# A change to a kernel

A Trainium2 kernel in raw Bass. Each change is traced through the code before it is run; then its result is given, and at the end why.

## The inputs

The reference program's inputs, by name, type and shape:

~~~text
x: float32 [1, 128, 256, 256]
L0_conv_x2d: float32 [1, 256, 256, 128]
L0_conv_norm_w: float32 [256]
L0_conv_norm_b: float32 [256]
L0_conv_qkv_w: float32 [768, 256]
L0_conv_x2d_w: float32 [8, 128]
L0_conv_gate_w: float32 [256, 256]
L0_conv_gate_b: float32 [256]
L0_conv_final_w: float32 [256, 256]
L0_conv_final_b: float32 [256]
L1_conv_w_in: float32 [768, 256]
L1_conv_b_in: float32 [768]
L1_conv_w_out: float32 [256, 256]
L1_conv_b_out: float32 [256]
~~~

## The kernel

This version passes the check below. Parts that the changes do not touch are left out, as marked.

~~~python
from contextlib import ExitStack
import numpy as np
import concourse.bass as bass
from concourse import mybir
F32 = mybir.dt.float32
F32R = mybir.dt.float32r
ALU = mybir.AluOpType
ACT = mybir.ActivationFunctionType
P = 128
ROWS, TOK, CH = 128, 256, 256
CB = CH // P
TB = TOK // P
GROUP = CH // 32
EPS = 1e-5
H0, D0 = 8, 32
HG = H0 * D0 // P
HPG = P // D0
PAIRS0 = H0 // 2
PAIR = 128
H1, D1 = 4, 64
HP = H1 // 2
BAND = 16
HALO = 32
WIN = P + HALO
SPAN = slice(P - HALO, P - HALO + 2 * WIN)
FAR = 1.0e30
HIGH, LOW = 0, 1
PRODUCTS = ((HIGH, HIGH), (LOW, HIGH), (HIGH, LOW))
UNROLL = 4
XSLOTS = 4
XCHUNK = 1024
QUAD = 32
JCHUNK = 2 * P // QUAD
class Row:
    def __init__(self, loop, base):
        self.loop, self.base = loop, base
    def __add__(self, n):
        return Row(self.loop, self.base + n)
    @property
    def exists(self):
        return self.loop is not None or 0 <= self.base < ROWS
    def times(self, per, plus=0, of=1):
        fixed = per * (self.base // of) + plus
        return fixed if self.loop is None else self.loop * (per * UNROLL // of) + fixed
    def tokens(self):
        return bass.ds(self.times(TOK), TOK)
def wait(eng, sem, value):
    if isinstance(value, int):
        if value > 0:
            eng.wait_ge(sem, value)
    else:
        eng.wait_ge(sem, value)
def over_rows(eng, before, after, body):
    for m in range(-before, UNROLL):
        body(Row(None, m))
    with eng.bass.Fori(0, ROWS // UNROLL - 2, engines=[eng.engine], hint_back_edge=True) as i:
        for k in range(UNROLL):
            body(Row(i, UNROLL + k))
    for m in range(ROWS - UNROLL, ROWS + after):
        body(Row(None, m))
def over_chunks(eng, count, body):
    body(lambda per, fixed: fixed, True)
    with eng.Fori(0, count // 2 - 2) as i:
        body(lambda per, fixed: i * per + (per + fixed), True)
    body(lambda per, fixed: (count // 2 - 1) * per + fixed, False)
def conv_preact_kernel(nc, xT, x_nat, pairT, w0_d, wf0_d, pair_w, vec0, w1_d, wf1_d, vec1, bv1, ident_d, group_d, band_d, x1T, outT):
    x_v = xT.rearrange("(c p) t -> p c t", p=P)
    x_tok_v = x_nat.rearrange("(b p) c -> p b c", p=P)
    x1_v = x1T.rearrange("(c p) t -> p c t", p=P)
    out_v = outT.rearrange("(c p) t -> p c t", p=P)
    with ExitStack() as ctx:
        def sb(name, shape, dt=F32):
            return ctx.enter_context(nc.sbuf_tensor(name, shape, dt))
        def sem(name):
            return ctx.enter_context(nc.semaphore(name))
        ident = sb("ident", [P, P])
        group_mean = sb("group_mean", [P, P])
        band = sb("band", [P, TB, WIN])
        w0 = sb("w0", [P, 2, CB, 4 * CH], F32R)
        wf0 = sb("wf0", [P, 2, CB, CH], F32R)
        pairw_sb = sb("pairw_sb", [P, QUAD])
        vec0_sb = sb("vec0_sb", [P, 4, CB])
        w1 = sb("w1", [P, 2, CB, 3 * CH], F32R)
        wf1 = sb("wf1", [P, 2, CB, CH], F32R)
        vec1_sb = sb("vec1_sb", [P, 3, CB])
        bv1_sb = sb("bv1_sb", [P, CH])
        minus_half = sb("minus_half", [P, CB])
        half_gate_b = sb("half_gate_b", [P, CB])
        b_q1 = sb("b_q1", [P, CB])
        gstat0 = sb("gstat0", [P, CB, ROWS * TOK // 512, 6])
        gstat1 = sb("gstat1", [P, CB, ROWS, 6])
        ch_mv = sb("ch_mv", [P, CB, 2])
# ... lines 93 to 104 left out
        neg_bias = sb("neg_bias", [P, TB, H0, TOK])
        x_sb = sb("x_sb", [P, XSLOTS, CB, TOK])
        x_tok = sb("x_tok", [P, 2, TB, CH])
        g_tok = sb("g_tok", [P, 2, TB, CH])
        g_sb = g_tok[:].rearrange("p r b c -> p r (b c)").rearrange("p r (c t) -> p r c t", c=CB)
        ln_st = sb("ln_st", [P, TB, 6])
        ln_mv = sb("ln_mv", [P, TB, 2])
        ln_var = sb("ln_var", [P, TB])
        ln_rstd = sb("ln_rstd", [P, TB])
        xn = sb("xn", [P, TB, CH])
        xnT = sb("xnT", [P, CB, TOK])
        src = sb("src", [P, 2, 2, CB, TOK], F32R)
        nqT = sb("nqT", [P, 2, 2, CB, TOK], F32R)
        kT = sb("kT", [P, 2, 2, CB, TOK], F32R)
        v_sb = sb("v_sb", [P, 4, TB, CH])
        gate = sb("gate", [P, 2, HG, TOK])
        prob = sb("prob", [P, H0, TB, TOK])
        row_min = sb("row_min", [P, H0, TB])
        row_sum = sb("row_sum", [P, H0, TB])
        row_inv = sb("row_inv", [P, H0, TB])
        probT = sb("probT", [P, HG, HPG, TB, TOK])
        att_sum = sb("att_sum", [P, HG, TOK])
        att = sb("att", [P, 2, HG, TOK], F32R)
        y_sb = sb("y_sb", [P, 2, CB, TOK])
        prob1 = prob[:].rearrange("p (r g a) b t -> p r g a b t", r=2, a=2)
        row_min1 = sb("row_min1", [P, 2, HP, 2, TB])
        row_sum1 = sb("row_sum1", [P, 2, HP, 2, TB])
        row_inv1 = sb("row_inv1", [P, 2, HP, 2, TB])
        probT1 = probT[:, :, 0:2].rearrange("p s a b t -> p s a (b t)")[:, :, :, 0:2 * WIN]
        stage = prob[:].rearrange("p h b t -> p (h b t)")
        sizes = (4 * CH, CH, 3 * CH)
        starts = (0, CB * 4 * CH, CB * 5 * CH)
        w0_in, wf0_in, w1_in = (stage[:, s0:s0 + CB * n].rearrange("p (c n) -> p c n", c=CB)
                                for s0, n in zip(starts, sizes))
        wf1_in = probT[:].rearrange("p s a b t -> p (s a b t)")[:, 0:CB * CH].rearrange("p (c n) -> p c n", c=CB)
        score = ctx.enter_context(nc.psum_tensor("score", [P, 4, TB, TOK], F32))
        turn = ctx.enter_context(nc.psum_tensor("turn", [P, 2 * TOK], F32))
        mix = ctx.enter_context(nc.psum_tensor("mix", [P, 2, TOK], F32))
        work = ctx.enter_context(nc.psum_tensor("work", [P, 2, 2, TOK], F32))
        consts_in = sem("consts_in")
# ... lines 145 to 184 left out
        k_done = [sem(f"k_done{n}") for n in range(2)]
        v_done = [sem(f"v_done{n}") for n in range(2)]
        gate_done = sem("gate_done")
        y_done = [sem(f"y_done{n}") for n in range(2)]
        y_stats = sem("y_stats")
        score_done = [sem(f"score_done{n}") for n in range(2)]
        min_done = [sem(f"min_done{n}") for n in range(2)]
        exp_done = [sem(f"exp_done{n}") for n in range(2)]
        inv_done = [sem(f"inv_done{n}") for n in range(2)]
        norm_done = [sem(f"norm_done{n}") for n in range(2)]
        turn_ps = [[sem(f"turn_ps{n}_{a}") for a in range(2)] for n in range(2)]
        turn_done = [[sem(f"turn_done{n}_{a}") for a in range(2)] for n in range(2)]
        mix_ps = [sem(f"mix_ps{n}") for n in range(2)]
        att_done = [sem(f"att_done{n}") for n in range(2)]
        prob1_clear = sem("prob1_clear")
        y_out = [[sem(f"y_out{n}_{s}") for s in range(2)] for n in range(2)]
        NXC = ROWS * TOK // XCHUNK
        XSTATS = CB * XCHUNK // 512
        NJC = TOK // JCHUNK
        pool_passed, act_passed, dve_passed, sp_passed, pe_passed = (
            sem(f"{e}_passed") for e in ("pool", "act", "dve", "sp", "pe"))
        def apart(eng, passed):
            eng.sem_inc(passed, 1)
        everything = slice(0, CH)
        weights = ((w0, w0_in, ((everything, -1.0), (slice(CH, 4 * CH), 1.0))),
                   (wf0, wf0_in, ((everything, 0.5),)),
                   (w1, w1_in, ((everything, -float(D1) ** -0.5), (slice(CH, 3 * CH), 1.0))),
                   (wf1, wf1_in, ((everything, 1.0),)))
        block = ctx.enter_context(nc.Block())
        @block.sync
        def _(sp):
            sp.wait_ge(pairw_clear, 1)
            for to, of in ((w0_in, w0_d), (wf0_in, wf0_d), (w1_in, w1_d), (wf1_in, wf1_d), (ident[:], ident_d),
                           (group_mean[:], group_d), (band[:], band_d), (pairw_sb[:, 0:H0], pair_w), (vec0_sb[:], vec0),
                           (vec1_sb[:], vec1)):
                sp.dma_start(to, of).then_inc(consts_in, 16)
            sp.dma_start(bv1_sb[:], bv1.broadcast_to([P, CH])).then_inc(consts_in, 16)
            def chunks(plus, more):
                for b in range(2):
                    wait(sp, x_chunk_used, plus(2 * XSTATS, XSTATS * (b - 1)))
                    apart(sp, sp_passed)
                    sp.dma_start(x_chunk[:, b], x_v[:, :, bass.ds(plus(2 * XCHUNK, b * XCHUNK), XCHUNK)]
                                 ).then_inc(x_chunk_in[b], 16)
            over_chunks(sp, NXC, chunks)
            def rows(n, of, to):
                def body(m):
                    if (m + -1).exists:
                        wait(sp, y_done[n], m.times(CB))
                        apart(sp, sp_passed)
                        sp.dma_start(to[:, :, (m + -1).tokens()], y_sb[:, (m.base - 1) % 2]
                                     ).then_inc(y_out[n][(m.base - 1) % 2], 16)
                    if (m + 3).exists and (m.loop is not None or m.base + 3 < ROWS):
                        slot = (m.base + 3) % XSLOTS
                        sp.dma_start(x_sb[:, slot], of[:, :, (m + 3).tokens()]).then_inc(x_in[n][slot], 16)
                        if n == 0:
                            wait(sp, g_done[0], (m + 3).times(1, -1))
                            apart(sp, sp_passed)
                            sp.dma_start(x_tok[:, (m.base + 3) % 2], x_tok_v[:, bass.ds((m + 3).times(TB), TB), :]
                                         ).then_inc(x_tok_in[(m.base + 3) % 2], 16)
                over_rows(sp, 3, 1, body)
                for s in range(2):
                    sp.wait_ge(y_out[n][s], 16 * ROWS // 2)
            rows(0, x_v, x1_v)
            rows(1, x1_v, out_v)
        @block.gpsimd
        def _(pool):
# ... lines 251 to 253 left out
            def power(n):
                pool.wait_ge(consts_set, 2)
                pool.wait_ge(gn_chain[n], 7)
                pool.tensor_tensor(gn_scale[n][:], gn_var[:], minus_half[:], ALU.pow).then_inc(gn_rstd[n], 1)
                pool.wait_ge(gn_ready[n], 1)
            power(0)
            pool.wait_ge(gn_row_done, 1)
            def body0(m):
                nxt, far = m + 1, m + 2
                def norms(r, g):
                    wait(pool, inv_done[0], r.times(PAIRS0, g + 1))
                    apart(pool, pool_passed)
                    for h in (2 * g, 2 * g + 1):
                        for ib in range(TB):
                            pool.tensor_scalar(prob[:, h, ib], prob[:, h, ib], row_inv[:, h, ib:ib + 1],
                                               1.0, ALU.mult, ALU.mult).then_inc(norm_done[0], 1)
                if m.exists:
                    norms(m, 1)
                if far.exists:
                    wait(pool, x_tok_in[m.base % 2], far.times(16, 16, of=2))
                    wait(pool, xn_done, m.times(TB, TB))
                    apart(pool, pool_passed)
                    g = g_tok[:, m.base % 2]
                    pool.tensor_tensor(g, x_tok[:, m.base % 2], gn_row[:, 0].unsqueeze(1).broadcast_to([P, TB, CH]),
                                       ALU.mult).then_inc(gn_scaled, 1)
                    wait(pool, gn_scaled, far.times(1, 1))
                    pool.tensor_tensor(g, g, gn_row[:, 1].unsqueeze(1).broadcast_to([P, TB, CH]), ALU.add
                                       ).then_inc(g_done[0], 1)
                if m.exists:
                    norms(m, 2)
                if far.exists:
                    wait(pool, ln_var_done, far.times(1, 1))
                    apart(pool, pool_passed)
                    pool.tensor_tensor(ln_rstd[:], ln_var[:], minus_half[:], ALU.pow).then_inc(ln_rstd_done, 1)
                if m.exists:
                    norms(m, 3)
                if nxt.exists:
                    norms(nxt, 0)
            over_rows(pool, 2, 0, body0)
            pool.wait_ge(turn_ps[0][1], PAIRS0 * ROWS)
            pool.memset(prob[:], 0.0).then_inc(prob1_clear, 1)
            power(1)
            def body1(m):
                far = m + 2
                def norms(r, g):
                    wait(pool, inv_done[1], r.times(HP, g + 1))
                    apart(pool, pool_passed)
                    for a in range(2):
                        for ib in range(TB):
                            w = prob1[:, r.base % 2, g, a, ib, ib * (TOK - WIN):ib * (TOK - WIN) + WIN]
                            pool.tensor_scalar(w, w, row_inv1[:, r.base % 2, g, a, ib:ib + 1], 1.0,
                                               ALU.mult, ALU.mult).then_inc(norm_done[1], 1)
                if m.exists:
                    norms(m, 0)
                if far.exists:
                    wait(pool, x_in[1][far.base % XSLOTS], far.times(16, 16, of=XSLOTS))
                    wait(pool, src_done[1], far.times(1, -1))
                    apart(pool, pool_passed)
                    for cb in range(CB):
                        ins = pool.tensor_scalar(g_sb[:, far.base % 2, cb], x_sb[:, far.base % XSLOTS, cb],
                                                 gn_scale[1][:, cb:cb + 1], gn_shift[1][:, cb:cb + 1],
                                                 ALU.mult, ALU.add)
                    ins.then_inc(g_done[1], 1)
                if m.exists:
                    norms(m, 1)
            over_rows(pool, 2, 0, body1)
        @block.tensor
        def _(pe):
            pe.wait_ge(consts_in, 16 * 11)
            def pair_bias(plus, more):
                for b in range(2):
                    wait(pe, pair_in[b], plus(16, 16))
                    wait(pe, bias_copied, plus(2, b - 1))
                    for n in range(P // QUAD):
                        ins = pe.matmul(score[n * QUAD:(n + 1) * QUAD, b].rearrange("p b t -> p (b t)"), pairw_sb[:],
                                        pair_chunk[:, b, 2 * n:2 * n + 2].rearrange("p j t -> p (j t)"),
                                        start=True, stop=True, skip_group_check=True)
                    ins.then_inc(bias_ps, 1)
                    wait(pe, bias_copied, plus(2, b + 1))
                    wait(pe, bias_done, plus(4, 2 * b - 2))
                    for n in range(2 * TB):
                        ins = pe.transpose(score[:, 2 + b, n // TB, n % TB * P:(n % TB + 1) * P],
                                           bias_rows[:, b, n * P:(n + 1) * P], ident[:])
                    ins.then_inc(bias_turned, 1)
            over_chunks(pe, NJC, pair_bias)
            def group_sums(n):
                pe.wait_ge(gn_chain[n], 2)
                pe.matmul(mix[:, 0, 0:CB], group_mean[:], ch_mv[:, :, 0], start=True, stop=True).then_inc(gn_ps[n], 1)
                pe.wait_ge(gn_chain[n], 6)
                pe.matmul(mix[:, 0, CB:2 * CB], group_mean[:], gn_sq[:], start=True, stop=True).then_inc(gn_ps[n], 1)
            group_sums(0)
            pe.wait_ge(gn_diag_set, 2 * CB)
            pe.matmul(turn[:], ones[:], gn_diag[:].rearrange("p n c q -> p (n c q)"), start=True, stop=True
                      ).then_inc(gn_row_ps, 1)
            pe.wait_ge(weights_set, sum(len(scales) for _, _, scales in weights))
            def project(out, w, cols, x):
                for cb in range(CB):
                    terms = [(kb, part) for kb in range(CB) for part in PRODUCTS]
                    for n, (kb, (of_w, of_x)) in enumerate(terms):
                        ins = pe.matmul(out[:, cb], w[:, of_w, kb, cols + cb * P:cols + (cb + 1) * P], x[:, of_x, kb],
                                        start=n == 0, stop=n == len(terms) - 1)
                return ins
            def project_tokens(out, w, cols, x):
                for tb in range(TB):
                    terms = [(kb, part) for kb in range(CB) for part in PRODUCTS]
                    for n, (kb, (of_w, of_x)) in enumerate(terms):
                        ins = pe.matmul(out[:, tb], x[:, of_x, kb, tb * P:(tb + 1) * P], w[:, of_w, kb, cols:cols + CH],
                                        start=n == 0, stop=n == len(terms) - 1)
                return ins
            def body0(m):
                last, nxt, far = m + -1, m + 1, m + 2
                x = src[:, nxt.base % 2]
                def scores(r, hg):
                    wait(pe, q_done[0], r.times(1, 1))
                    wait(pe, k_done[0], r.times(1, 1))
                    wait(pe, min_done[0], r.times(TB * H0, TB * HPG * hg))
                    for ib in range(TB):
                        for n, (of_q, of_k) in enumerate(PRODUCTS):
                            for h in range(HPG):
                                q = slice(h * D0, (h + 1) * D0)
                                ins = pe.matmul(score[:, h, ib], nqT[q, r.base % 2, of_q, hg, ib * P:(ib + 1) * P],
                                                kT[q, r.base % 2, of_k, hg], start=n == 0, stop=n == len(PRODUCTS) - 1)
                    ins.then_inc(score_done[0], 1)
                def turns(h):
                    wait(pe, norm_done[0], m.times(TB * H0, TB * (h + 1)))
                    if h % 2 == 0:
                        wait(pe, turn_done[0][1], m.times(PAIRS0, h // 2))
                    else:
                        wait(pe, turn_done[0][0], m.times(PAIRS0, h // 2 + 1))
                    for jb in range(TB):
                        for ib in range(TB):
                            ins = pe.transpose(turn[:, jb * TOK + ib * P:jb * TOK + (ib + 1) * P],
                                               prob[:, h, ib, jb * P:(jb + 1) * P], ident[:])
                    ins.then_inc(turn_ps[0][h % 2], 1)
                def mixes(r, hg):
                    wait(pe, v_done[0], r.times(1, 1))
                    wait(pe, att_sum_done, r.times(1, 0))
                    for a in range(2):
                        wait(pe, turn_done[0][a], r.times(PAIRS0, HPG // 2 * (hg + 1)))
                    for jb in range(TB):
                        for h in range(HPG):
                            c = (HPG * hg + h) * D0
                            ins = pe.matmul(mix[h * D0:(h + 1) * D0, hg], v_sb[:, r.base % 2, jb, c:c + D0],
                                            probT[:, hg, h, jb], start=jb == 0, stop=jb == TB - 1,
                                            skip_group_check=True)
                    ins.then_inc(mix_ps[0], 1)
                if m.exists:
                    scores(m, 1)
# ... lines 402 to 435 left out
                if far.exists:
                    wait(pe, xn_done, far.times(TB, TB))
                    wait(pe, v_done[0], nxt.times(1, 1))
                    for cb in range(CB):
                        for tb in range(TB):
                            ins = pe.transpose(work[:, 0, cb, tb * P:(tb + 1) * P],
                                               xn[:, tb, cb * P:(cb + 1) * P], ident[:])
                    ins.then_inc(t2_done, 1)
                if m.exists:
                    turns(6)
                if nxt.exists:
                    if last.exists:
                        wait(pe, y_done[0], last.times(CB, CB))
                    else:
                        wait(pe, k_done[0], nxt.times(1, 1))
                    project(work[:, 1], w0, 3 * CH, x).then_inc(gate_ps, 1)
                if m.exists:
                    turns(7)
            over_rows(pe, 2, 1, body0)
            group_sums(1)
            pe.wait_ge(y_done[0], CB * ROWS)
            pe.wait_ge(prob1_clear, 1)
            def body1(m):
                last, nxt = m + -1, m + 1
                x = src[:, nxt.base % 2]
                def scores(r, g):
                    wait(pe, q_done[1], r.times(HP, HP))
                    wait(pe, k_done[1], r.times(HP, HP))
                    wait(pe, min_done[1], r.times(4 * HP, 4 * (g + 1 - HP)))
                    for ib in range(TB):
                        j0 = ib * (TOK - WIN)
                        for n, (of_q, of_k) in enumerate(PRODUCTS):
                            for a in range(2):
                                q = slice(a * D1, (a + 1) * D1)
                                ins = pe.matmul(score[:, 2 * g + a, ib, 0:WIN],
                                                nqT[q, r.base % 2, of_q, g, ib * P:(ib + 1) * P],
                                                kT[q, r.base % 2, of_k, g, j0:j0 + WIN],
                                                start=n == 0, stop=n == len(PRODUCTS) - 1)
                                if ib == TB - 1 and n == len(PRODUCTS) - 1:
                                    ins.then_inc(score_done[1], 1)
                def turns(r, g, a):
                    wait(pe, norm_done[1], r.times(4 * HP, 4 * g + 2 * (a + 1)))
                    if a == 0:
                        wait(pe, turn_done[1][1], r.times(HP, g))
                    else:
                        wait(pe, turn_done[1][0], r.times(HP, g + 1))
                    apart(pe, pe_passed)
                    for n, (jb, ib) in enumerate(((1, 0), (1, 1), (0, 0), (0, 1))):
                        ins = pe.transpose(turn[:, n * P:(n + 1) * P], prob1[:, r.base % 2, g, a, ib, jb * P:(jb + 1) * P],
                                           ident[:])
                    ins.then_inc(turn_ps[1][a], 1)
                def mixes(r, g):
                    wait(pe, v_done[1], r.times(1, 1))
                    wait(pe, att_done[1], r.times(1, 0))
                    for a in range(2):
                        wait(pe, turn_done[1][a], r.times(HP, g + 1))
                    for jb in range(TB):
                        i0 = jb * (TOK - WIN)
                        for a in range(2):
                            c = (2 * g + a) * D1
                            ins = pe.matmul(mix[a * D1:(a + 1) * D1, g, i0:i0 + WIN], v_sb[:, r.base % 4, jb, c:c + D1],
                                            probT1[:, g, a, (1 - jb) * WIN:(2 - jb) * WIN], start=jb == 0, stop=jb == TB - 1,
                                            skip_group_check=True)
                    ins.then_inc(mix_ps[1], 1)
                if m.exists:
                    scores(m, 0)
                    scores(m, 1)
                if last.exists:
                    turns(last, 1, 0)
                if nxt.exists:
                    wait(pe, src_done[1], nxt.times(1, 1))
                    wait(pe, v_done[1], m.times(1, 1))
                    project(work[:, 0], w1, 0, x).then_inc(q_ps[1], 1)
                if last.exists:
                    turns(last, 1, 1)
                if nxt.exists:
                    wait(pe, y_done[1], m.times(CB, -CB))
                    project(work[:, 1], w1, CH, x).then_inc(k_ps[1], 1)
# ... lines 514 to 518 left out
                if nxt.exists:
                    wait(pe, q_done[1], nxt.times(HP, HP))
                    project_tokens(work[:, 0], w1, 2 * CH, x).then_inc(v_ps[1], 1)
                if m.exists:
                    turns(m, 0, 1)
                if last.exists:
                    wait(pe, att_done[1], last.times(1, 1))
                    if nxt.exists:
                        wait(pe, k_done[1], nxt.times(HP, HP))
                    else:
                        wait(pe, y_done[1], m.times(CB, -CB))
# ... lines 530 to 532 left out
        def _(act):
# ... lines 534 to 540 left out
            def pair_bias(plus, more):
                for b in range(2):
                    wait(act, bias_ps, plus(2, b + 1))
                    apart(act, act_passed)
                    if more:
                        act.dma_start(pair_chunk[:, b], pairT[:, bass.ds(plus(2 * JCHUNK, (b + 2) * JCHUNK), JCHUNK), :]
                                      ).then_inc(pair_in[b], 16)
                    wait(act, bias_turned, plus(2, b - 1))
                    act.activation(bias_rows[:, b], score[:, b].rearrange("p b t -> p (b t)"), ACT.Copy,
                                   scale=-float(D0) ** -0.5).then_inc(bias_copied, 1)
            over_chunks(act, NJC, pair_bias)
            def body0(m):
                last, nxt, far = m + -1, m + 1, m + 2
                def exps(r, h):
                    for ib in range(TB):
                        wait(act, min_done[0], r.times(TB * H0, TB * h + ib + 1))
                        act.activation(prob[:, h, ib], prob[:, h, ib], ACT.Exp, bias=row_min[:, h, ib:ib + 1],
                                       scale=-1.0, accum_out=row_sum[:, h, ib:ib + 1]).then_inc(exp_done[0], 1)
                def turn_copy(h):
                    wait(act, turn_ps[0][0], m.times(PAIRS0, h // 2 + 1))
                    wait(act, mix_ps[0], m.times(HG, h // HPG - 1))
                    act.copy(probT[:, h // HPG, h % HPG].rearrange("p b t -> p (b t)"), turn[:]).then_inc(turn_done[0][0], 1)
                if m.exists:
                    turn_copy(0)
                    exps(m, 4)
                    exps(m, 5)
                if nxt.exists:
                    wait(act, q_ps[0], nxt.times(1, 1))
                    act.copy(nqT[:, nxt.base % 2, HIGH], work[:, 0]).then_inc(q_high[0], 1)
                if last.exists:
                    wait(act, att_sum_done, last.times(1, 1))
                    wait(act, y_ps[0], last.times(1, 0))
                    act.copy(att[:, HIGH], att_sum[:]).then_inc(att_high[0], 1)
                if m.exists:
                    exps(m, 6)
                if nxt.exists:
                    wait(act, k_ps[0], nxt.times(1, 1))
                    act.copy(kT[:, nxt.base % 2, HIGH], work[:, 1]).then_inc(k_high[0], 1)
                if m.exists:
                    turn_copy(2)
                    exps(m, 7)
                if nxt.exists:
                    wait(act, v_ps[0], nxt.times(1, 1))
                    act.copy(v_sb[:, nxt.base % 2], work[:, 0]).then_inc(v_done[0], 1)
                if m.exists:
                    turn_copy(4)
# ... lines 587 to 596 left out
                                       ).then_inc(xnT_done, 1)
                if m.exists:
                    turn_copy(6)
                if nxt.exists:
                    exps(nxt, 3)
                    wait(act, gate_ps, nxt.times(1, 1))
                    wait(act, att_sum_done, nxt.times(1, -1))
                    for hg in range(HG):
                        act.activation(gate[:, nxt.base % 2, hg], work[:, 1, hg], ACT.Tanh, scale=0.5,
                                       bias=half_gate_b[:, hg:hg + 1]).then_inc(gate_done, 1)
            over_rows(act, 2, 1, body0)
            def body1(m):
                last, nxt = m + -1, m + 1
                def exps(g, a):
                    for ib in range(TB):
                        w = prob1[:, m.base % 2, g, a, ib, ib * (TOK - WIN):ib * (TOK - WIN) + WIN]
                        wait(act, min_done[1], m.times(4 * HP, 4 * g + 2 * a + ib + 1))
                        act.activation(w, w, ACT.Exp, bias=row_min1[:, m.base % 2, g, a, ib:ib + 1], scale=-1.0,
                                       accum_out=row_sum1[:, m.base % 2, g, a, ib:ib + 1]).then_inc(exp_done[1], 1)
                def turn_copy(r, g):
                    wait(act, turn_ps[1][0], r.times(HP, g + 1))
                    wait(act, mix_ps[1], r.times(HP, g + 1 - HP))
                    act.copy(probT1[:, g, 0], turn[:, SPAN]).then_inc(turn_done[1][0], 1)
                if m.exists:
                    exps(0, 0)
                if last.exists:
                    turn_copy(last, 1)
                if m.exists:
                    exps(0, 1)
                if nxt.exists:
                    wait(act, q_ps[1], nxt.times(1, 1))
                    for hp in range(HP):
                        act.activation(nqT[:, nxt.base % 2, HIGH, hp], work[:, 0, hp], ACT.Identity,
                                       bias=b_q1[:, hp:hp + 1]).then_inc(q_high[1], 1)
                if m.exists:
                    exps(1, 0)
                if nxt.exists:
                    wait(act, k_ps[1], nxt.times(1, 1))
                    for hp in range(HP):
                        act.activation(kT[:, nxt.base % 2, HIGH, hp], work[:, 1, hp], ACT.Identity,
                                       bias=vec1_sb[:, 1, hp:hp + 1]).then_inc(k_high[1], 1)
                if last.exists:
                    wait(act, mix_ps[1], last.times(HP, HP))
                    wait(act, y_ps[1], last.times(1, 0))
                    act.copy(att[:, HIGH], mix[:]).then_inc(att_high[1], 1)
                if m.exists:
                    turn_copy(m, 0)
                    exps(1, 1)
            over_rows(act, 1, 1, body1)
        @block.vector
        def _(dve):
            dve.wait_ge(consts_in, 16 * 11)
            dve.tensor_scalar(half_gate_b[:], vec0_sb[:, 2], 0.5, None, ALU.mult).then_inc(consts_set, 1)
            dve.tensor_scalar(b_q1[:], vec1_sb[:, 0], -float(D1) ** -0.5, None, ALU.mult)
            n = 0
            for w, w_in, scales in weights:
                for cols, scale in scales:
                    n += 1
                    dve.wait_ge(high_set, n)
                    dve.scalar_tensor_tensor(out=w[:, LOW, :, cols], in0=w_in[:, :, cols], scalar=scale,
                                             in1=w[:, HIGH, :, cols].bitcast(F32), op0=ALU.mult, op1=ALU.subtract
                                             ).then_inc(weights_set, 1)
            dve.wait_ge(consts_set, 2)
            def chunks(plus, more):
                for b in range(2):
                    wait(dve, x_chunk_in[b], plus(16, 16))
                    apart(dve, dve_passed)
                    for cb in range(CB):
                        for t in range(XCHUNK // 512):
# ... lines 666 to 668 left out
                    wait(dve, bias_turned, plus(2, b + 1))
                    apart(dve, dve_passed)
                    keys = bass.ds(plus(2 * JCHUNK, b * JCHUNK), JCHUNK)
                    for ib in range(TB):
# ... lines 673 to 676 left out
            def group_norm(n, stat):
                for cb in range(CB):
                    dve.bn_aggr(ch_mv[:, cb], stat[:, cb].rearrange("p n s -> p (n s)")).then_inc(gn_chain[n], 1)
                dve.wait_ge(gn_ps[n], 1)
                dve.tensor_copy(gn_mean[:], mix[:, 0, 0:CB]).then_inc(gn_chain[n], 1)
                dve.wait_ge(gn_chain[n], 3)
                dve.tensor_tensor(gn_dev[:], ch_mv[:, :, 0], gn_mean[:], ALU.subtract).then_inc(gn_chain[n], 1)
# ... lines 684 to 687 left out
                dve.wait_ge(gn_ps[n], 2)
                dve.tensor_scalar(gn_var[:], mix[:, 0, CB:2 * CB], EPS, None, ALU.add).then_inc(gn_chain[n], 1)
                dve.wait_ge(gn_rstd[n], 1)
                dve.scalar_tensor_tensor(out=gn_shift[n][:], in0=gn_mean[:], scalar=-1.0, in1=gn_scale[n][:],
# ... lines 692 to 695 left out
            for n, of in enumerate((gn_scale[0], gn_shift[0])):
                for cb in range(CB):
                    dve.tensor_scalar(gn_diag[:, n, cb], ident[:], of[:, cb:cb + 1], None, ALU.mult).then_inc(gn_diag_set, 1)
            dve.wait_ge(gn_row_ps, 1)
            dve.tensor_copy(gn_row[:].rearrange("p n c -> p (n c)"), turn[:]).then_inc(gn_row_done, 1)
            dve.wait_ge(bias_done, TB * NJC)
            def split(n, m, x):
                dve.tensor_copy(src[:, m.base % 2, HIGH], x).then_inc(src_high[n], 1)
                wait(dve, src_high[n], m.times(1, 1))
                dve.tensor_tensor(src[:, m.base % 2, LOW], x, src[:, m.base % 2, HIGH].bitcast(F32), ALU.subtract
                                  ).then_inc(src_done[n], 1)
            def residual(n, last, bank, bias):
                wait(dve, y_ps[n], last.times(1, 1))
                wait(dve, y_out[n][last.base % 2], last.times(16, 0, of=2))
                if n == 0:
                    wait(dve, x_in[n][last.base % XSLOTS], last.times(16, 16, of=XSLOTS))
                    apart(dve, dve_passed)
                for ob in range(CB):
                    dve.scalar_tensor_tensor(out=y_sb[:, last.base % 2, ob], in0=work[:, bank, ob], scalar=bias[:, ob:ob + 1],
                                             in1=x_sb[:, last.base % XSLOTS, ob], op0=ALU.add, op1=ALU.add
                                             ).then_inc(y_done[n], 1)
            def body0(m):
                last, nxt, far = m + -1, m + 1, m + 2
                def mins(r, h):
                    wait(dve, score_done[0], r.times(HG, h // HPG + 1))
                    wait(dve, turn_ps[0][h % 2], r.times(PAIRS0, h // 2 + 1 - PAIRS0))
                    apart(dve, dve_passed)
                    for ib in range(TB):
                        dve.tensor_tensor_reduce(prob[:, h, ib], score[:, h % HPG, ib], neg_bias[:, ib, h],
                                                 1.0, 3.0e38, ALU.add, ALU.min, row_min[:, h, ib:ib + 1]
                                                 ).then_inc(min_done[0], 1)
                def inverse(r, g):
                    wait(dve, exp_done[0], r.times(TB * H0, 2 * TB * (g + 1)))
                    dve.reciprocal(row_inv[:, 2 * g:2 * g + 2], row_sum[:, 2 * g:2 * g + 2]).then_inc(inv_done[0], 1)
                def turn_copy(h):
                    wait(dve, turn_ps[0][1], m.times(PAIRS0, h // 2 + 1))
                    wait(dve, mix_ps[0], m.times(HG, h // HPG - 1))
                    dve.tensor_copy(probT[:, h // HPG, h % HPG].rearrange("p b t -> p (b t)"), turn[:]
                                    ).then_inc(turn_done[0][1], 1)
# ... lines 735 to 738 left out
                if last.exists:
                    wait(dve, mix_ps[0], last.times(HG, HG))
                    wait(dve, gate_done, last.times(HG, HG))
                    wait(dve, att_done[0], last.times(1, 0))
# ... lines 743 to 794 left out
                if last.exists:
                    for ob in range(CB):
                        wait(dve, y_done[0], last.times(CB, ob + 1))
                        apart(dve, dve_passed)
                        at = slice(last.base, last.base + 1) if last.loop is None else bass.ds(last.times(1), 1)
                        dve.bn_stats(gstat1[:, ob, at], y_sb[:, last.base % 2, ob]).then_inc(y_stats, 1)
                if far.exists:
                    wait(dve, xnT_done, far.times(CB, CB))
                    wait(dve, gate_ps, far.times(1, -1))
                    split(0, far, xnT[:])
                if m.exists:
                    turn_copy(7)
            over_rows(dve, 2, 1, body0)
            dve.wait_ge(y_stats, CB * ROWS)
            group_norm(1, gstat1)
            dve.wait_ge(prob1_clear, 1)
            def body1(m):
                last, nxt, far = m + -1, m + 1, m + 2
                def mins(g):
                    for a in range(2):
                        wait(dve, score_done[1], m.times(2 * HP, 2 * g + a + 1))
                        wait(dve, turn_ps[1][a], m.times(HP, g + 1 - 2 * HP))
                        apart(dve, dve_passed)
                        for ib in range(TB):
                            j0 = ib * (TOK - WIN)
                            dve.tensor_tensor_reduce(prob1[:, m.base % 2, g, a, ib, j0:j0 + WIN],
                                                     score[:, 2 * g + a, ib, 0:WIN], band[:, ib], 1.0, 3.0e38,
                                                     ALU.add, ALU.min, row_min1[:, m.base % 2, g, a, ib:ib + 1]
                                                     ).then_inc(min_done[1], 1)
                def inverse(g):
                    wait(dve, exp_done[1], m.times(4 * HP, 4 * (g + 1)))
                    dve.reciprocal(row_inv1[:, m.base % 2, g], row_sum1[:, m.base % 2, g]).then_inc(inv_done[1], 1)
                def turn_copy(r, g):
                    wait(dve, turn_ps[1][1], r.times(HP, g + 1))
                    wait(dve, mix_ps[1], r.times(HP, g + 1 - HP))
                    dve.tensor_copy(probT1[:, g, 1], turn[:, SPAN]).then_inc(turn_done[1][1], 1)
                def low(to, at, bias, done):
                    for hp in range(HP):
                        dve.scalar_tensor_tensor(out=to[:, nxt.base % 2, LOW, hp], in0=work[:, at, hp],
                                                 scalar=bias[:, hp:hp + 1], in1=to[:, nxt.base % 2, HIGH, hp].bitcast(F32),
                                                 op0=ALU.add, op1=ALU.subtract).then_inc(done, 1)
                if (last + -1).exists:
                    residual(1, last + -1, 1, vec1_sb[:, 2])
                if m.exists:
                    mins(0)
                    mins(1)
                    inverse(0)
                if last.exists:
                    turn_copy(last, 1)
                if nxt.exists:
                    wait(dve, q_high[1], nxt.times(HP, HP))
                    low(nqT, 0, b_q1, q_done[1])
                    wait(dve, k_high[1], nxt.times(HP, HP))
                    low(kT, 1, vec1_sb[:, 1], k_done[1])
                if last.exists:
                    wait(dve, att_high[1], last.times(1, 1))
                    dve.tensor_tensor(att[:, LOW], mix[:], att[:, HIGH].bitcast(F32), ALU.subtract
                                      ).then_inc(att_done[1], 1)
                if far.exists:
                    wait(dve, g_done[1], far.times(1, 1))
                    wait(dve, v_ps[1], far.times(1, -1))
                    split(1, far, g_sb[:, far.base % 2])
                if m.exists:
                    inverse(1)
                if nxt.exists:
                    wait(dve, v_ps[1], nxt.times(1, 1))
                    dve.tensor_tensor(v_sb[:, nxt.base % 4], work[:, 0], bv1_sb[:].unsqueeze(1).broadcast_to([P, TB, CH]),
                                      ALU.add).then_inc(v_done[1], 1)
                if m.exists:
                    turn_copy(m, 0)
            over_rows(dve, 2, 2, body1)
def channels(v):
    return np.asarray(v).reshape(CB, P).T
def rows_first(w, cols):
    return np.ascontiguousarray(np.asarray(w).reshape(CB, P, cols).transpose(1, 0, 2))
def kernel(**inputs):
# ... lines 871 to 882 left out
    queries = c[:, None, None] + P * np.arange(TB)[None, :, None]
# ... lines 884 to 904 left out
    aps = {n: nc.dram_tensor(n, v.shape, F32, kind="ExternalInput").ap() for n, v in arrays.items()}
    aps["x1T"] = nc.dram_tensor("x1T", (CH, ROWS * TOK), F32, kind="Internal").ap()
    aps["outT"] = nc.dram_tensor("outT", (CH, ROWS * TOK), F32, kind="ExternalOutput").ap()
# ... lines 908 to 912 left out
~~~

## The check

Each version is built for the chip and then run in the instruction-level simulator with its race detector on. The run must end, and the outputs must be finite and agree with the reference within bounds. A version can fail by a data race, a semaphore race, a deadlock, NaN or inf, wrong values, a read of memory that it has not written, or a refusal by the build. The simulator fills memory that was never written with NaN and refuses most reads of bytes that still belong to an earlier tile.

## Change 1, to the kernel above

~~~diff
--- before.py
+++ after.py
@@ -22,7 +22,8 @@
 BAND = 16
 HALO = 32
 WIN = P + HALO
-SPAN = slice(P - HALO, P - HALO + 2 * WIN)
+EDGE = 2 * HALO
+SPAN = slice(0, TOK + EDGE)
 FAR = 1.0e30
 HIGH, LOW = 0, 1
 PRODUCTS = ((HIGH, HIGH), (LOW, HIGH), (HIGH, LOW))
@@ -74,6 +75,7 @@
         def sem(name):
             return ctx.enter_context(nc.semaphore(name))
         ident = sb("ident", [P, P])
+        ident_edge = sb("ident_edge", [P, P])
         group_mean = sb("group_mean", [P, P])
         band = sb("band", [P, TB, WIN])
         w0 = sb("w0", [P, 2, CB, 4 * CH], F32R)
@@ -117,6 +119,7 @@
         nqT = sb("nqT", [P, 2, 2, CB, TOK], F32R)
         kT = sb("kT", [P, 2, 2, CB, TOK], F32R)
         v_sb = sb("v_sb", [P, 4, TB, CH])
+        v_edge = sb("v_edge", [P, 2, CH])
         gate = sb("gate", [P, 2, HG, TOK])
         prob = sb("prob", [P, H0, TB, TOK])
         row_min = sb("row_min", [P, H0, TB])
@@ -126,7 +129,8 @@
         att_sum = sb("att_sum", [P, HG, TOK])
         att = sb("att", [P, 2, HG, TOK], F32R)
         y_sb = sb("y_sb", [P, 2, CB, TOK])
-        prob1 = prob[:].rearrange("p (r g a) b t -> p r g a b t", r=2, a=2)
+        prob1 = prob[:].rearrange("p h b t -> p (h b t)")[:, 0:2 * H1 * 2 * WIN].rearrange(
+            "p (r g a t) -> p r g a t", r=2, g=HP, a=2)
         row_min1 = sb("row_min1", [P, 2, HP, 2, TB])
         row_sum1 = sb("row_sum1", [P, 2, HP, 2, TB])
         row_inv1 = sb("row_inv1", [P, 2, HP, 2, TB])
@@ -197,6 +201,7 @@
         mix_ps = [sem(f"mix_ps{n}") for n in range(2)]
         att_done = [sem(f"att_done{n}") for n in range(2)]
         prob1_clear = sem("prob1_clear")
+        v_edge_done = sem("v_edge_done")
         y_out = [[sem(f"y_out{n}_{s}") for s in range(2)] for n in range(2)]
         NXC = ROWS * TOK // XCHUNK
         XSTATS = CB * XCHUNK // 512
@@ -291,6 +296,7 @@
                     norms(nxt, 0)
             over_rows(pool, 2, 0, body0)
             pool.wait_ge(turn_ps[0][1], PAIRS0 * ROWS)
+            pool.memset(v_edge[:], 0.0)
             pool.memset(prob[:], 0.0).then_inc(prob1_clear, 1)
             power(1)
             def body1(m):
@@ -300,7 +306,7 @@
                     apart(pool, pool_passed)
                     for a in range(2):
                         for ib in range(TB):
-                            w = prob1[:, r.base % 2, g, a, ib, ib * (TOK - WIN):ib * (TOK - WIN) + WIN]
+                            w = prob1[:, r.base % 2, g, a, ib * WIN:(ib + 1) * WIN]
                             pool.tensor_scalar(w, w, row_inv1[:, r.base % 2, g, a, ib:ib + 1], 1.0,
                                                ALU.mult, ALU.mult).then_inc(norm_done[1], 1)
                 if m.exists:
@@ -455,6 +461,7 @@
             group_sums(1)
             pe.wait_ge(y_done[0], CB * ROWS)
             pe.wait_ge(prob1_clear, 1)
+            pe.transpose(turn[:, TOK:TOK + P], prob[:, 0, 0, 0:P], ident[:])
             def body1(m):
                 last, nxt = m + -1, m + 1
                 x = src[:, nxt.base % 2]
@@ -480,22 +487,24 @@
                     else:
                         wait(pe, turn_done[1][0], r.times(HP, g + 1))
                     apart(pe, pe_passed)
-                    for n, (jb, ib) in enumerate(((1, 0), (1, 1), (0, 0), (0, 1))):
-                        ins = pe.transpose(turn[:, n * P:(n + 1) * P], prob1[:, r.base % 2, g, a, ib, jb * P:(jb + 1) * P],
-                                           ident[:])
-                    ins.then_inc(turn_ps[1][a], 1)
+                    of = prob1[:, r.base % 2, g, a]
+                    pe.transpose(turn[:, 0:P], of[:, 0:P], ident[:])
+                    pe.transpose(turn[:, P:TOK], of[:, WIN + HALO:2 * WIN], ident[:])
+                    pe.transpose(turn[0:EDGE, TOK:TOK + P], of[:, WIN - HALO:WIN + HALO], ident_edge[:]
+                                 ).then_inc(turn_ps[1][a], 1)
                 def mixes(r, g):
                     wait(pe, v_done[1], r.times(1, 1))
                     wait(pe, att_done[1], r.times(1, 0))
                     for a in range(2):
                         wait(pe, turn_done[1][a], r.times(HP, g + 1))
-                    for jb in range(TB):
-                        i0 = jb * (TOK - WIN)
+                    wait(pe, v_edge_done, r.times(2, 2))
+                    terms = [(v_sb[:, r.base % 4, jb], slice(jb * P, (jb + 1) * P), slice(jb * P, (jb + 1) * P))
+                             for jb in range(TB)] + [(v_edge[:, r.base % 2], slice(P - HALO, P + HALO), slice(TOK, TOK + EDGE))]
+                    for n, (v, queries, of) in enumerate(terms):
                         for a in range(2):
                             c = (2 * g + a) * D1
-                            ins = pe.matmul(mix[a * D1:(a + 1) * D1, g, i0:i0 + WIN], v_sb[:, r.base % 4, jb, c:c + D1],
-                                            probT1[:, g, a, (1 - jb) * WIN:(2 - jb) * WIN], start=jb == 0, stop=jb == TB - 1,
-                                            skip_group_check=True)
+                            ins = pe.matmul(mix[a * D1:(a + 1) * D1, g, queries], v[:, c:c + D1], probT1[:, g, a, of],
+                                            start=n == 0, stop=n == len(terms) - 1, skip_group_check=True)
                     ins.then_inc(mix_ps[1], 1)
                 if m.exists:
                     scores(m, 0)
@@ -609,7 +618,7 @@
                 last, nxt = m + -1, m + 1
                 def exps(g, a):
                     for ib in range(TB):
-                        w = prob1[:, m.base % 2, g, a, ib, ib * (TOK - WIN):ib * (TOK - WIN) + WIN]
+                        w = prob1[:, m.base % 2, g, a, ib * WIN:(ib + 1) * WIN]
                         wait(act, min_done[1], m.times(4 * HP, 4 * g + 2 * a + ib + 1))
                         act.activation(w, w, ACT.Exp, bias=row_min1[:, m.base % 2, g, a, ib:ib + 1], scale=-1.0,
                                        accum_out=row_sum1[:, m.base % 2, g, a, ib:ib + 1]).then_inc(exp_done[1], 1)
@@ -642,10 +651,18 @@
                 if m.exists:
                     turn_copy(m, 0)
                     exps(1, 1)
+                if nxt.exists:
+                    wait(act, v_done[1], nxt.times(1, 1))
+                    wait(act, mix_ps[1], nxt.times(HP, -HP))
+                    act.copy(v_edge[0:HALO, nxt.base % 2], v_sb[0:HALO, nxt.base % 4, 1]).then_inc(v_edge_done, 1)
+                    act.copy(v_edge[HALO:EDGE, nxt.base % 2], v_sb[P - HALO:P, nxt.base % 4, 0]).then_inc(v_edge_done, 1)
+            act.wait_ge(prob1_clear, 1)
             over_rows(act, 1, 1, body1)
         @block.vector
         def _(dve):
             dve.wait_ge(consts_in, 16 * 11)
+            dve.tensor_copy(ident_edge[:, 0:HALO], ident[:, P - HALO:P])
+            dve.tensor_copy(ident_edge[:, HALO:P], ident[:, 0:P - HALO])
             dve.tensor_scalar(half_gate_b[:], vec0_sb[:, 2], 0.5, None, ALU.mult).then_inc(consts_set, 1)
             dve.tensor_scalar(b_q1[:], vec1_sb[:, 0], -float(D1) ** -0.5, None, ALU.mult)
             n = 0
@@ -816,8 +833,7 @@
                         wait(dve, turn_ps[1][a], m.times(HP, g + 1 - 2 * HP))
                         apart(dve, dve_passed)
                         for ib in range(TB):
-                            j0 = ib * (TOK - WIN)
-                            dve.tensor_tensor_reduce(prob1[:, m.base % 2, g, a, ib, j0:j0 + WIN],
+                            dve.tensor_tensor_reduce(prob1[:, m.base % 2, g, a, ib * WIN:(ib + 1) * WIN],
                                                      score[:, 2 * g + a, ib, 0:WIN], band[:, ib], 1.0, 3.0e38,
                                                      ALU.add, ALU.min, row_min1[:, m.base % 2, g, a, ib:ib + 1]
                                                      ).then_inc(min_done[1], 1)
~~~

### Trace

1. Hunks in order.
 - `EDGE = 64`; `SPAN = slice(0, 320)`, formerly 96..416, still 320 columns of `turn`.
 - New SBUF `ident_edge` (512 B per partition) and `v_edge` (2 slots, 2 KiB).
 - `prob1` is compacted to `[P, r, g, a, 320]` in the first 2560 of 4096 columns of `prob`.
 - New semaphore `v_edge_done`.
 - Pool: memset of `v_edge` ahead of the memset of `prob`; `norms` uses the packed window.
 - PE: one transpose of zeros into `turn[:, 256:384]`; `turns` uses three transposes instead of four; `mixes` has three terms and waits on `v_edge_done`.
 - ACT: packed `exps`, a `prob1_clear` wait, two `v_edge` copies per row.
 - DVE: two copies build `ident_edge`; `mins` writes the packed window.

2. Packed window. 2*H1*2*WIN = 2*4*2*160 = 2560; divided by r*g*a = 8 this gives 320, so `ib*WIN:(ib+1)*WIN` covers 0..159 and 160..319. `mins`, `exps` and `norms` all use that same slice. Window 0 holds keys 0..159 and window 1 keys 96..255, because `kT[..., j0:j0 + WIN]` is unchanged with j0 = 0 and 96.

3. Transposes. `of[:, 0:P]` is window 0, keys 0..127, placed in `turn` 0..127. `of[:, WIN + HALO:2 * WIN]` is columns 192..319, or window 1 offsets 32..159, keys 128..255, placed in 128..255. `of[:, 128:192]` is window 0 keys 128..159 followed by window 1 keys 96..127: 64 columns, hence output partitions 0..63. The output `turn[0:64, 256:384]` is 64 by 128, which fits the shapes.

4. Does `ident_edge` select the right queries? Its columns 0..31 are `ident` columns 96..127, and 32..127 are 0..95. The Trainium skill's tensor-engine page gives a transpose as `out = in.T @ identity`, so output column n takes local query 96+n for n < 32 and n-32 after. Edge columns 0..63 are therefore local queries 96..127, then 0..31. For partitions 0..31 (window 0) the useful part is queries 96..127 against keys 128..159; columns 32..63 there are queries 0..31 against the same keys, beyond the band of 16. For partitions 32..63 (window 1), columns 32..63 are queries 128..159 against keys 96..127; columns 0..31 are queries 224..255 against those keys. The cross parts should be zeros through `band` and FAR. The mask values are set in omitted lines of `kernel`; BAND = 16 and the old windows, which overlapped freely, fit that reading. The permutation is square and one-hot, so it works as a multiply.

5. `mixes`. The edge term uses query slice 96..159 and `probT1` columns 256..319. `v_edge` rows 0..31 come from `v_sb[0:32, ..., 1]` (keys 128..159) and rows 32..63 from `v_sb[96:128, ..., 0]` (keys 96..127). They match step 3. Each query therefore receives its own 128 keys plus its neighbouring 32.

6. Accumulation flags. `mix` is 2*256*4 = 2 KiB, one bank. Only n = 0 has `start`. Is columns 128..255 at n = 1 without a start a stale sum? For a = 0 the start clears the bits of the whole bank on quadrants 0 and 1, for a = 1 on quadrants 2 and 3. So n = 1 finds clear bits in 128..255 and overwrites; n = 2 adds onto 96..159, set by then. `mixes(r, 1)` clears bits again, but the g = 0 data stays and its group is complete. Sums are right.

7. Unwritten bytes in `turn`. Both turn copies read all 128 partitions of columns 0..319, while the edge transpose writes only partitions 0..63. Partitions 64..127 of 256..319 come from `pe.transpose(turn[:, TOK:TOK + P], prob[:, 0, 0, 0:P], ident[:])`, zeros once. Later starts clear bits, not data. `v_edge` rows 64..127 are zeros from the Pool memset, so the product is finite and zero.

8. Could that initial transpose collide? The previous readers of `turn` are the layer 0 copies; PE already waited on `turn_done[0][a]` for the last row in its `mixes`. Its source follows `prob1_clear`. The next writer of those `prob` bytes is DVE `mins(0)` of row 0, which waits on `score_done[1]` at 1, incremented by a later PE matmul; matmuls complete in program order. That wait closes it.

9. `v_edge` initialisation has no increment of its own. Each Q7 core works through its queue in order and the `prob` memset completes only when all eight have finished, so `prob1_clear` covers the earlier memset. ACT waits for it before its first write, and PE does as well.

10. `ident_edge`. DVE waits `consts_in` for 16*11 first, then writes; PE's `weights_set` wait follows DVE increments issued after those copies, on a strict FIFO engine. The two copies do not read each other's output.

11. `v_edge` slots and counts. At m = -1, nxt = 0: `v_done[1]` >= 1, the `mix_ps` value is -2 and skipped, slot 0 written, `v_edge_done` = 2; `mixes(0, g)` waits for 2. At m = 1, nxt = 2: `mix_ps[1]` >= 2*2-2 = 2, row 0 finished, slot 0 free. At m = 5 in the loop, nxt = 6: `mix_ps` >= 10, rows 0..4, slot 0 last read by row 4. At m = 127, nxt = 128 does not exist; the total is 256, which `mixes(127)` needs.

12. Is `v_sb` overwritten under the ACT read? Row nxt+4 uses the same slot; DVE writes it after `inverse(1)` of row m+4, whose `exp_done` increments come after this ACT copy. Ordered.

13. Deadlock. At the end of iteration m ACT waits for `v_done` of m+1. DVE reaches it after `inverse(1)`, fed by `exps(1, 1)` already issued. PE's `project_tokens` needs `q_done` of m+1, fed by ACT's `q_high` earlier. `mix_ps` at 2m was already awaited by the `att` copy of this iteration. PE lines near `project_tokens` are partly left out; the printed ACT `turn_copy(m, 0)` precedes the new wait, so the visible partners of those turns have been issued. No cycle appears.

14. Legality and space. ACT copies 32 partitions at starts 0, 96 and 32, all quadrant starts; the Trainium skill does not say that input and output must start together. Outputs in `mix` stay at partition 0 or 64. Growth is 2.5 KiB; the sum cannot be formed because declarations are left out.

15. Weighing. No race, stale byte or wrong index remains. The riskiest new access is the 128-partition read of `turn` 256..319, closed by the zero transpose before `body1`; the one-hot `ident_edge` is the residual uncertainty. The forecast is a pass.

Verdict before the run: it passes the check (chance of passing: 82 in 100).

### Result

The version passed the check. It also gave the right result on a Trainium2 chip.

## Why change 1 passed

A near version failed with a data race:

~~~text
RaceCondition: Serialization hazard (Pool instruction with Q7 core 0 writing SBUF partitions 64-79 then Pool instruction with Q7 core 4 writing SBUF partitions 64-79): the earlier instruction is Pool instruction #2442 and engine Pool is only synchronized with Pool instructions through #2441 when the current instruction issues; two Q7 cores both reading, or both writing, the same 16 SBUF partitions at the same time can corrupt data and hang the Pool engine (seen on trn2 hardware). Make the Pool engine wait for the earlier instruction's completion before it issues the current one.
Earlier instruction:
[cut]
~~~

From that version to this one (the hunks that bear on the fault; 3 others are left out):

~~~diff
--- before.py
+++ after.py
@@ -297,9 +297,9 @@
             over_rows(pool, 2, 0, body0)
             pool.wait_ge(turn_ps[0][1], PAIRS0 * ROWS)
-            pool.memset(v_edge[EDGE:P], 0.0)
+            pool.memset(v_edge[:], 0.0)
             pool.memset(prob[:], 0.0).then_inc(prob1_clear, 1)
             power(1)
             def body1(m):
-                nxt, far = m + 1, m + 2
+                far = m + 2
                 def norms(r, g):
                     wait(pool, inv_done[1], r.times(HP, g + 1))
@@ -323,11 +323,4 @@
                 if m.exists:
                     norms(m, 1)
-                if nxt.exists:
-                    wait(pool, v_done[1], nxt.times(1, 1))
-                    wait(pool, mix_ps[1], nxt.times(HP, -HP))
-                    apart(pool, pool_passed)
-                    pool.tensor_copy(v_edge[0:HALO, nxt.base % 2], v_sb[0:HALO, nxt.base % 4, 1]).then_inc(v_edge_done, 1)
-                    pool.tensor_copy(v_edge[HALO:EDGE, nxt.base % 2], v_sb[P - HALO:P, nxt.base % 4, 0]
-                                     ).then_inc(v_edge_done, 1)
             over_rows(pool, 2, 0, body1)
         @block.tensor
@@ -659,4 +652,10 @@
                     turn_copy(m, 0)
                     exps(1, 1)
+                if nxt.exists:
+                    wait(act, v_done[1], nxt.times(1, 1))
+                    wait(act, mix_ps[1], nxt.times(HP, -HP))
+                    act.copy(v_edge[0:HALO, nxt.base % 2], v_sb[0:HALO, nxt.base % 4, 1]).then_inc(v_edge_done, 1)
+                    act.copy(v_edge[HALO:EDGE, nxt.base % 2], v_sb[P - HALO:P, nxt.base % 4, 0]).then_inc(v_edge_done, 1)
+            act.wait_ge(prob1_clear, 1)
             over_rows(act, 1, 1, body1)
         @block.vector
~~~

The easiest place to break was the pair of Pool clears before `body1`. Here `pool.memset(v_edge[:], 0.0)` starts at partition 0, as `pool.memset(prob[:], 0.0)` does, so each Q7 core clears the same 16 partitions in both and meets only its own earlier work.

The near version wrote `pool.memset(v_edge[EDGE:P], 0.0)`. With EDGE = 64 the cores count from partition 64, so core 0 writes 64-79; the next memset, from partition 0, gives 64-79 to core 4. No wait stands between them. That is the message's case, core 0 then core 4. The earlier instruction's text is cut, but in the lines that differ only this memset starts at 64. Synchronisation "only" through #2441 fits `pool.wait_ge(turn_ps[0][1], PAIRS0 * ROWS)` just above it.

The rule comes from the message and the counting from the operand's start partition. The GPSIMD page adds that consecutive Pool instructions are no barrier between cores.

The near version's Pool copy into `v_edge[HALO:EDGE]`, from partition 32, likely met the same hazard beside `norms`; not run. `act.copy` removes it from Pool. PE and ACT both wait on `prob1_clear` before touching `v_edge`.

The trace in hindsight. One sentence is false: step 5 ends by giving each query its neighbouring 32 keys, but the edge term writes only `mix` columns 96..159, so the other queries receive their own 128 keys alone. Step 9 came nearest to the deciding place: it closes the missing increment on the `v_edge` memset through `prob1_clear`. It does not check that both memsets start at partition 0, so the hazard between different Q7 cores, which sank the near version, was not examined. Step 15 names the `turn` 256..319 read as riskiest; its zero transpose does close that read. The counts in steps 2, 3, 6 and 11 recompute: 320 columns, 64 output partitions, a 2 KiB bank, `mix_ps` at 2 and 10, and 256 increments. Step 4 rested on the left-out mask values and step 13 on left-out PE lines. The result settles both, along with the `ident_edge` doubt, the partition-shifted ACT copies and the space left open in step 14.

To carry over. When a change adds a Pool instruction on a partition slice next to another Pool instruction, count the Q7 cores from each operand's start partition. If different cores then write the same 16 partitions, look for a wait on the earlier instruction's completion.
